# A change to a kernel

A Trainium2 kernel in Tile. Each change is traced through the code before it is run; then its result is given, and at the end why.

## The inputs

From the reference program:

~~~python
kernel_name = 'mk_seq_preln_d4_jaxref_r8_cfc5b4'
~~~

The reference program's inputs, by name, type and shape:

~~~text
L0_attn_x: float32 [1, 2048, 128]
L0_attn_Wqkv: float32 [384, 128]
L0_attn_bqkv: float32 [384]
L0_attn_Wo: float32 [128, 128]
L0_attn_bo: float32 [128]
L0_ffn_w1: float32 [128, 512]
L0_ffn_b1: float32 [512]
L0_ffn_w2: float32 [512, 128]
L0_ffn_b2: float32 [128]
L1_attn_Wq: float32 [128, 16, 64]
L1_attn_bq: float32 [16, 64]
L1_attn_Wk: float32 [128, 16, 64]
L1_attn_bk: float32 [16, 64]
L1_attn_Wv: float32 [128, 16, 64]
L1_attn_bv: float32 [16, 64]
L1_attn_Wo: float32 [16, 64, 128]
L1_attn_bo: float32 [128]
L1_ffn_w_gate: int32 [384, 128]
L1_ffn_w_up: int32 [384, 128]
L1_ffn_w_down: int32 [128, 384]
L2_attn_Wp: float32 [128, 128]
L2_attn_bp: float32 [128]
L2_attn_Wq: float32 [128, 128]
L2_attn_bq: float32 [128]
L2_attn_Wk: float32 [128, 128]
L2_attn_bk: float32 [128]
L2_attn_Wv: float32 [128, 128]
L2_attn_bv: float32 [128]
L2_attn_Wo: float32 [128, 128]
L2_attn_bo: float32 [128]
L2_ffn_router_w: float32 [128, 8]
L2_ffn_router_b: float32 [8]
L2_ffn_expert_w: float32 [8, 128, 128]
L2_ffn_expert_b: float32 [8, 128]
L3_attn_Wk: float32 [32, 128]
L3_attn_Wv: float32 [32, 128]
L3_attn_Wq: float32 [32, 128]
L3_attn_Wo: float32 [128, 32]
L3_attn_ckw: float32 [32, 4]
L3_attn_ckb: float32 [32]
L3_attn_cvw: float32 [32, 4]
L3_attn_cvb: float32 [32]
L3_attn_cqw: float32 [32, 4]
L3_attn_cqb: float32 [32]
L3_attn_mW1: float32 [32, 32]
L3_attn_mW2: float32 [32, 32]
L3_attn_aW: float32 [32, 128]
L3_attn_ab: float32 [32]
L3_attn_eW: float32 [32, 128]
L3_attn_eb: float32 [32]
L3_attn_tW: float32 [32, 128]
L3_attn_tb: float32 [32]
L3_attn_norm_g: float32 [128]
L3_attn_gW: float32 [128, 128]
L3_attn_gb: float32 [128]
L3_ffn_gate_w: float32 [8, 128]
L3_ffn_gate_b: float32 [8]
L3_ffn_w1: float32 [8, 128, 176]
L3_ffn_b1: float32 [8, 176]
L3_ffn_w3: float32 [8, 128, 176]
L3_ffn_b3: float32 [8, 176]
L3_ffn_w2: float32 [8, 176, 128]
L3_ffn_b2: float32 [8, 128]
L3_ffn_sw1: float32 [128, 176]
L3_ffn_sb1: float32 [176]
L3_ffn_sw3: float32 [128, 176]
L3_ffn_sb3: float32 [176]
L3_ffn_sw2: float32 [176, 128]
L3_ffn_sb2: float32 [128]
~~~

## The kernel

This version passes the check below. Parts that the changes do not touch are left out, as marked.

~~~python
from contextlib import ExitStack
import numpy as np
import concourse.bass as bass
import concourse.tile as tile
from concourse import mybir
from concourse._compat import with_exitstack
from concourse.masks import make_identity
F32 = mybir.dt.float32
F32R = mybir.dt.float32r
I32 = mybir.dt.int32
BF = mybir.dt.bfloat16
AF = mybir.ActivationFunctionType
# ... lines 13 to 20 left out
def f32(ap):
    return ap.bitcast(F32)
def f32r(ap):
# ... lines 24 to 35 stand in the diff
        self.cur = None
        self.held = [None, None]
        self.bank = 0
# ... lines 39 to 53 stand in the diff
        except StopIteration:
            y = None
            s.gens.pop(0)
            if not s.gens:
                self.streams.remove(s)
        self.cur = None
        s.free = y == FREE
# ... lines 61 to 87 stand in the diff
        free = [(self.bank + 1 + i) % n for i in range(n) if self.held[(self.bank + 1 + i) % n] is None]
        if s is None:
            b = free[0]
        else:
            b = free[0] if free else s.bank
            if s.bank is not None:
                self.held[s.bank] = None
            s.bank = b
            self.held[b] = s
        self.bank = b
# ... lines 98 to 100 left out
    def more_banks(self, name):
        t = [self.ps_s.tile([128, 1024], F32, tag="s", name=f"{name}{i}") for i in range(2)]
        self.late = [t[i][:, 512 * k:512 * k + 512] for i in range(2) for k in range(2)]
        self.held += [None] * 4
    def fewer_banks(self):
        self.held = self.held[:2]
        self.bank = 0
    def split(self, hi, lo, src, act=False):
        nc = self.nc
        if act:
            nc.scalar.copy(hi, src)
        else:
            nc.vector.tensor_copy(hi, src)
        nc.vector.tensor_tensor(lo, src, f32(hi), ALU.subtract)
    def load_split(self, pool, stage, src, n, name, tag="wraw"):
        nc = self.nc
        hi = pool.tile([128, n], F32R, name=name + "_hi")
        lo = pool.tile([128, n], F32R, name=name + "_lo")
        for o in range(0, n, 512):
# ... lines 120 to 122 left out
            self.split(hi[:, o:o + m], lo[:, o:o + m], raw[:, :m], act=True)
# ... lines 124 to 130 left out
    def g_ln(self, xt, n, pool, hi, lo, xf=None, xbufs=1, act=True, q=""):
# ... lines 132 to 143 left out
        nc.gpsimd.tensor_tensor(rs[:, :n], rs[:, :n], self.cneg[:, :n], ALU.pow)
# ... lines 145 to 151 left out
        for i in range(n):
            nc.tensor.transpose(pt[:, i * 128:(i + 1) * 128], xh[:, i, :], self.ident)
        yield HOLD
        if xf is not None:
            nc.scalar.copy(xf[:, :w], pt[:, :w])
            nc.vector.tensor_copy(hi, pt[:, :w])
            nc.vector.tensor_tensor(lo, xf[:, :w], f32(hi), ALU.subtract)
        else:
            self.split(hi, lo, pt[:, :w], act=act)
        yield
    def setup(self):
# ... lines 163 to 165 left out
        self.ps_s = ctx.enter_context(tc.tile_pool(name="ps_s", bufs=2, space=PSUM))
        self.ps_o = ctx.enter_context(tc.tile_pool(name="ps_o", bufs=1, space=PSUM))
# ... lines 168 to 174 stand in the diff
        nc.vector.memset(self.cpos, 0.5)
        self.x2d = d.tile([N, D], F32, name="x2d")
# ... lines 177 to 183 left out
    def layer0(self):
        nc, tc, I = self.nc, self.tc, self.I
        with ExitStack() as c:
# ... lines 187 to 189 left out
            xd = I["x"].rearrange("(h p) d -> p h d", p=128)
# ... lines 191 to 195 left out
            wqkv = self.load_split(pw, p2, I["p0w"][:, 0:384], 384, "wqkv")
            P0 = pw.tile([128, 396], F32, name="P0")
            nc.sync.dma_start(P0, I["p0"])
# ... lines 199 to 263 left out
            def front(g):
                for i in range(4):
                    yield from front_head(g, i)
                yield from front_shift(g)
            vaug = []
            for i in range(2):
# ... lines 270 to 272 left out
                vaug.append(va)
# ... lines 274 to 285 left out
            qkz = {}
            def stacks(p):
# ... lines 288 to 293 stand in the diff
                    yield from stack_part(p, S, xs, u)
                yield from spread(p, S)
# ... lines 296 to 318 left out
            def post(p, hf, ob):
                g = p // 2
                if hf == 0:
                    at[p] = p2.tile([128, 2, 16, 8], F32, tag="at", name=f"at{p}")
                pt = self.pm(f"ot{p}_{hf}")
                for i in range(4):
                    nc.tensor.transpose(pt[:, i * 128:(i + 1) * 128], ob[:, i * 128:(i + 1) * 128], self.ident)
                yield HOLD
                rc = p2.tile([128, 4, 4], F32, tag="rc", name=f"rc{p}_{hf}")
                pv = pt.rearrange("p (c q d) -> p c q d", c=4, q=4)
                nc.vector.reciprocal(rc, pv[:, :, :, 8])
                for a in range(2):
                    dst = at[p][:, a].rearrange("p (hf r c) d -> p hf c r d", hf=2, r=2)[:, hf]
                    nc.vector.tensor_tensor(dst, pv[:, :, 2 * a:2 * a + 2, 0:8], rc[:, :, 2 * a:2 * a + 2].unsqueeze(3).to_broadcast([128, 4, 2, 8]), ALU.mult)
                yield
                if hf == 0:
                    return
                pt = self.pm(f"att{p}")
                aT = p2.tile([128, 256], F32, tag="aT", name=f"aT{p}", bufs=1)
                for a in range(2):
                    nc.tensor.transpose(pt[:, a * 128:(a + 1) * 128], at[p][:, a].rearrange("p j d -> p (j d)"), self.ident)
                yield HOLD
                nc.vector.tensor_copy(aT, pt[:, :256])
                yield
                po = self.pm(f"po{p}")
                for a in range(2):
                    nc.tensor.matmul(po[:, a * 128:(a + 1) * 128], aT[:, a * 128:(a + 1) * 128], woT, start=True, stop=True)
                yield HOLD
                if g not in x1:
                    x1[g] = x0[g]
                    nc.gpsimd.tensor_tensor(x1[g], x1[g], bo.unsqueeze(1).to_broadcast([128, 4, 128]), ALU.add)
# ... lines 350 to 356 stand in the diff
                yield from self.g_ln(xt, 4, self.q2, xh[:, 0], xh[:, 1], act=False)
                hT = self.q1.tile([128, 4, 512], F32, tag="f_h", name=f"f_h{g}")
                for ch in range(4):
                    ph = self.pm(f"ph{g}_{ch}")
                    self.mm3(ph, (w1[0][:, ch * 128:(ch + 1) * 128], w1[1][:, ch * 128:(ch + 1) * 128]), (xh[:, 0], xh[:, 1]))
                    yield HOLD
                    nc.vector.tensor_scalar(hT[:, ch, :], ph, b1[:, ch:ch + 1], None, ALU.add)
                    yield
                hf = hT.rearrange("p c t -> p (c t)")
                nc.scalar.activation(hf, hf, AF.Gelu)
                nc.gpsimd.tensor_tensor(xt, xt, b2.unsqueeze(1).to_broadcast([128, 4, 128]), ALU.add)
                for _ in range(4):
                    yield
                py = self.pm(f"py{g}")
                for i in range(4):
                    for ch in range(4):
                        nc.tensor.matmul(py[:, i * 128:(i + 1) * 128], hT[:, ch, i * 128:(i + 1) * 128], w2[:, ch, :], start=(ch == 0), stop=(ch == 3))
                    yield HOLD
                nc.vector.tensor_tensor(xt, py.rearrange("p (i d) -> p i d", i=4), xt, ALU.add)
                yield
                r = 512 * g + 1
                if g < 3:
                    nc.sync.dma_start(self.x2d[r:r + 512, :].rearrange("(i p) d -> p i d", p=128), xt)
                else:
                    nc.sync.dma_start(self.x2d[r:r + 384, :].rearrange("(i p) d -> p i d", p=128), xt[:, 0:3])
                    nc.sync.dma_start(self.x2d[r + 384:N, :], xt[0:127, 3, :])
                    nc.sync.dma_start(self.x2d[0:1, :], xt[127:128, 3, :])
                yield from self.l1_prep(g, xt)
                if g == ORDER[2]:
                    yield from self.bound1(3)
                if g == ORDER[3]:
                    yield from self.queries(2, self.x2T)
                    yield from self.queries(3, self.x3T)
            pend = []
            def flush():
                while pend:
                    pend.pop(0)()
            def attention(p, obs=None):
                qz, kz = qkz[p]
                va = vaug[p % 2]
                step = self.step if obs is None else (lambda: None)
                new = []
                O = {}
                def av(hf, t, E):
                    if t == 0:
                        O[hf] = (self.ps_o, self.ps_t)[hf].tile([128, 512], F32, tag="ot"[hf], name=f"O{p}_{hf}")
                    for a in range(2):
                        for r in range(2):
                            o = (a * 2 + r) * 32
                            nc.tensor.matmul(O[hf][o:o + 32, :], va[:, a, t, :], E[a][:, r * 512:(r + 1) * 512], start=(t == 0), stop=(t == 15), tile_position=(0, o))
                    if t == 15:
                        ob = obs[hf] if obs else p2.tile([128, 512], F32, tag="ob", name=f"ob{p}_{hf}")
# ... lines 409 to 415 stand in the diff
                        for a in range(2):
                            ps = self.ps_s.tile([128, 1024], F32, tag="s", name=f"s{p}_{hf}_{t}_{a}")
                            for r in range(2):
                                o = (a * 2 + r) * 32
                                nc.tensor.matmul(ps[:, r * 512:(r + 1) * 512], f32r(kz[o:o + 25, t, :]), f32r(qz[o:o + 25, 8 * hf + 4 * r:8 * hf + 4 * r + 4, :]), start=True, stop=True, tile_position=(o, 0))
                            e = p2.tile([128, 1024], F32, tag="E", name=f"E{p}_{hf}_{t}_{a}", bufs=5)
                            nc.scalar.activation(e, ps, AF.Exp, scale=ISQ8)
                            E.append(e)
# ... lines 424 to 426 left out
                        pend.append(lambda hf=hf, t=t, E=E: av(hf, t, E))
# ... lines 428 to 432 left out
            wqk = self.load_split(pw, p2, I["p0w"][:, 384:1408], 1024, "wqk")
            for _ in fr:
                pass
# ... lines 436 to 443 stand in the diff
                next(sp)
            for _ in front_shift(g0):
# ... lines 446 to 448 left out
            self.fewer_banks()
            for g in ORDER[1:]:
# ... lines 451 to 457 stand in the diff
            b1 = P1[:, 256:260]
# ... lines 459 to 477 stand in the diff
                            for a in range(2):
                                for r in range(2):
                                    o = (a * 2 + r) * 32
                                    h = 2 * pairs[k] + a
# ... lines 482 to 489 stand in the diff
        nc, tc = self.nc, self.tc
        with tc.tile_pool(name="rm", bufs=1) as pool, tc.For_i(0, 16, 1) as h:
# ... lines 492 to 495 left out
            for off, dst in ((0, qT), (8, kT)):
                for j in range(16):
                    pt = self.pm(f"rm_p{off}_{j}")
                    nc.tensor.transpose(pt[:8, :128], t[:, 0, j * 24 + off:j * 24 + off + 8], self.ident)
# ... lines 500 to 509 left out
            nc.tensor.transpose(pt[:16, :128], mm, self.ident)
# ... lines 511 to 513 left out
    def prep_pools(self, c):
# ... lines 515 to 518 left out
        nc.sync.dma_start(P2, self.I["p2"])
# ... lines 520 to 526 left out
        self.ready = [-1] * NG
        self.carry1 = self.q1.tile([128, 2, 1], F32R, name="carry1")
        self.x3T = self.q1.tile([128, 2, 513], F32R, name="x3T")
    def weights1(self):
        nc, I = self.nc, self.I
        for half in range(2):
            for k, (o, s) in enumerate(((1024, 1.0), (0, 0.125))):
# ... lines 534 to 539 stand in the diff
                self.split(w[:, 0], w[:, 1], raw)
                yield
                for j in range(2):
                    nc.sync.dma_start(self.WQK[4 * half:4 * half + 4, :, 2 * k + j, :].rearrange("q p c -> p q c"), f32(w)[:, j].rearrange("p (q c) -> p q c", q=4))
                yield
        for half in range(2):
# ... lines 546 to 551 stand in the diff
            nc.sync.dma_start(self.WV[half], f32(w))
            yield
# ... lines 554 to 584 left out
    def l1_prep(self, g, xt):
# ... lines 586 to 598 left out
        xq = (xT[:, 0, 0:512], xT[:, 1, 0:512])
        for hf in range(2):
# ... lines 601 to 606 stand in the diff
                o = slice(1 + 128 * i, 129 + 128 * i)
                self.mm3(pv, (xT[:, 0, o], xT[:, 1, o]), (f32r(wv[:, 0]), f32r(wv[:, 1])))
                yield HOLD
                vs = self.q2.tile([128, 512], F32, tag="kh", name=f"vs{g}_{i}_{hf}")
# ... lines 611 to 613 left out
            for p in range(4 * hf, 4 * hf + 4):
# ... lines 615 to 618 left out
                self.ready[g] = p
# ... lines 620 to 657 left out
    def general_attention(self):
        nc, tc, I = self.nc, self.tc, self.I
        att = self.dram.tile([N, 1024], F32, name="g_att")
        with tc.tile_pool(name="gp1", bufs=1) as p1:
            P3 = p1.tile([128, 1152], F32, name="g_P3")
            nc.sync.dma_start(P3, I["p3"])
            for hd in range(16):
# ... lines 665 to 679 left out
                with tc.For_i(0, 16, 1) as sc:
# ... lines 681 to 695 left out
                    nc.vector.reciprocal(m[:, 5:6], m[:, 4:5])
                    ET = p1.tile([128, 2048], F32, tag="g_ET", name=f"g_ET{hd}")
                    for t in range(4):
                        pt = self.pm(f"g_t{hd}_{t}")
                        for j in range(4):
                            o = 512 * t + 128 * j
                            nc.tensor.transpose(pt[:, 128 * j:128 * j + 128], E[:, o:o + 128], self.ident)
# ... lines 703 to 709 left out
            with tc.For_i(0, 16, 1) as sc:
# ... lines 711 to 715 left out
                for p in range(8):
                    pt = self.pm(f"g_at{p}")
                    nc.tensor.transpose(pt[:, :128], a[:, 0, 128 * p:128 * p + 128], self.ident)
# ... lines 719 to 724 left out
    def l1_block(self, b, seq, early=False):
        nc = self.nc
        p2 = self.a2
# ... lines 728 to 733 stand in the diff
        S = {}
        def fin(p):
            s = S.pop(p)
            ob, es = s["ob"], s["es"].rearrange("p (a t s) -> p a t s", a=2, t=tt)
            dn = self.pm(f"dn{b}_{p}")
            for a in range(2):
                for k in range(tt):
                    nc.tensor.matmul(dn[64 * a:64 * a + 64, :w], self.ones, es[:, a, k], start=(k == 0), stop=(k == tt - 1), tile_position=(0, 64 * a))
            yield HOLD
            rc = p2.tile([128, 512], F32, tag="rc", name=f"rc1{b}_{p}", bufs=1)
            nc.vector.reciprocal(rc[:, :w], dn[:, :w])
            yield
            nc.vector.tensor_tensor(ob[:, :w], ob[:, :w], rc[:, :w], ALU.mult)
            yield
            yield
            acc = self.pm(f"acc{b}_{p}")
            for i in range(nt):
                nc.tensor.matmul(acc[:, 128 * i:128 * i + 128], ob[:, 128 * i:128 * i + 128], self.wo1[:, p, :], start=True, stop=True)
            yield HOLD
            nc.vector.tensor_tensor(x3[:, :nt], acc[:, :w].rearrange("p (i d) -> p i d", i=nt), x3[:, :nt], ALU.add)
        def av(p, ts, E):
# ... lines 755 to 758 left out
            for k, t in enumerate(ts):
                for a in range(2):
                    nc.tensor.matmul(s["O"][64 * a:64 * a + 64, :w], s["v"][t // 4][:, t % 4, 64 * a:64 * a + 64], Ev[:, a, k], start=(n + k == 0), stop=(n + k == 15), tile_position=(0, 64 * a))
# ... lines 762 to 765 left out
            elif m == 1:
                nc.vector.tensor_tensor(s["es"], s["E"], E, ALU.add)
            elif m + 1 == pool[0] if pool else False:
                s["E"] = E
            elif m in pool:
# ... lines 771 to 774 left out
                nc.vector.tensor_tensor(s["es"], s["es"], E, ALU.add)
            if n + tt == 16:
                s["ob"] = p2.tile([128, 512], F32, tag="on", name=f"on{b}_{p}")
# ... lines 778 to 785 stand in the diff
            if p not in S:
                qq = p2.tile([128, 3, 512], F32, tag="qq", name=f"qq{b}_{p}")
# ... lines 788 to 792 left out
                S[p] = dict(qq=qq, n=0, v={}, k={}, O=(self.ps_t if alt else self.ps_o).tile([128, 512], F32, tag="t" if alt else "o", name=f"O1{b}_{p}"),
                            es=p2.tile([128, 1024], F32, tag="es", name=f"es{b}_{p}"))
            s = S[p]
            qq = s["qq"]
            for t in ts:
                u = t // 4
                if u not in s["v"]:
                    while self.ready[u] < p:
                        self.turn()
                    kd = p2.tile([128, 2, 512], F32, tag="kd", name=f"kd{b}_{p}_{u}", bufs=3)
                    vt = p2.tile([128, 4, 128], F32, tag="vt", name=f"vt{b}_{p}_{u}", bufs=3)
# ... lines 804 to 806 left out
            ps = self.ps_s.tile([128, 2, 512], F32, tag="s", name=f"s1{b}_{p}_{ts[0]}")
            for k, t in enumerate(ts):
# ... lines 809 to 815 left out
                for a in range(2):
                    h = slice(64 * a, 64 * a + 64)
                    nc.tensor.matmul(ps[:, a, o], f32r(kd[h, a, c]), f32r(qq[h, 2, :w]), start=False, stop=True, tile_position=(64 * a, 0))
            E = p2.tile([128, 1024], F32, tag="E", name=f"E1{b}_{p}_{ts[0]}", bufs=5)
            nc.scalar.activation(E, ps.rearrange("p a s -> p (a s)"), AF.Exp, bias=self.nshift)
            self.step()
            if prev is not None:
# ... lines 823 to 826 left out
        self.drain_queue("fin")
        return x3
    def select(self, b, x3):
        nc = self.nc
        r0, w = BLOCKS[b]
        nt = w // 128
        xg = self.a2.tile([128, 4, 128], F32, tag="xg", name=f"xg{b}", bufs=1)
        nc.sync.dma_start(xg[:, :nt], self.x3g[r0:r0 + w, :].rearrange("(i p) d -> p i d", p=128))
        nc.vector.copy_predicated(x3[:, :nt], self.gmask.unsqueeze(2).to_broadcast([128, nt, 128]), xg[:, :nt])
    def layer1_on(self, prep):
        nc, tc, I = self.nc, self.tc, self.I
        with ExitStack() as c:
            pw = c.enter_context(tc.tile_pool(name="a1w", bufs=1))
            self.a2 = c.enter_context(tc.tile_pool(name="a1p2", bufs=2))
            P3 = pw.tile([128, 1152], F32, name="P3")
            nc.sync.dma_start(P3, I["p3"])
# ... lines 843 to 845 left out
            nc.vector.memset(self.ones, 1.0)
            self.tw = c.enter_context(tc.tile_pool(name="tw", bufs=1))
# ... lines 848 to 863 stand in the diff
            for b in range(len(BLOCKS)):
                self.select(b, x3)
                if getattr(self, "upto", 99) == 1:
# ... lines 867 to 885 stand in the diff
        nc.sync.dma_start(T, I["p4"])
        SC = float(np.float32(1.0 / 127.0))
        hi, lo = tw.tile([128, 768], F32R, name="wgu_hi"), tw.tile([128, 768], F32R, name="wgu_lo")
        self.WD = tw.tile([128, 384], F32, name="WD")
        for j in range(3):
# ... lines 891 to 896 stand in the diff
            yield
            if j < 2:
                nc.vector.tensor_scalar(wf[:, :384], wf[:, :384], SC, None, ALU.mult)
                self.split(hi[:, c], lo[:, c], wf[:, :384])
# ... lines 901 to 903 left out
        self.wgu = (hi, lo)
# ... lines 905 to 907 left out
        for nme, n in (("wp", 128), ("l2qkv", 384), ("we", 1024), ("kvq", 128), ("aet", 96), ("gW", 128)):
            hi, lo = tw.tile([128, n], F32R, name=nme + "_hi"), tw.tile([128, n], F32R, name=nme + "_lo")
            for c in range(0, n, 512):
# ... lines 911 to 916 stand in the diff
            split.append((hi, lo))
            o += n
        self.wp, self.wqkv, self.we, self.wkvq, self.waet, self.wg3 = split
        self.w13d = self.dram.tile([14, 128, 4, 128], F32, name="w13d")
        for q in range(0, 14, 2):
# ... lines 922 to 927 stand in the diff
            for s in range(2):
                for k in range(2):
# ... lines 930 to 940 left out
        ident = self.ident
# ... lines 942 to 945 left out
        for o in (64, 96):
            nc.gpsimd.tensor_copy(self.KI[:, :, o:o + 32], ident[0:32, 0:32].unsqueeze(1).to_broadcast([32, 4, 32]))
        nc.gpsimd.tensor_copy(self.QI[:, :, 64:96], ident[0:32, 0:32].unsqueeze(1).to_broadcast([32, 4, 32]))
        self.HI, self.EE = [], []
        for i in range(2):
# ... lines 951 to 954 left out
            self.EE.append(t2)
            for o in (64, 96):
                nc.gpsimd.tensor_copy(t[96:128, o:o + 32], ident[96:128, 96:128])
            self.HI.append(t)
# ... lines 959 to 961 left out
    def tail_setup(self):
# ... lines 963 to 965 left out
        st["s1"] = t2.tile([128, 32], F32, tag="stk1", name="stk1_init", bufs=3)
        st["s2"] = t2.tile([128, 32], F32, tag="stk2", name="stk2_init", bufs=3)
        st["w2n"] = t2.tile([64, 32], F32, tag="w2n", name="w2n_init")
        nc.gpsimd.memset(st["s1"], 0.0)
        nc.gpsimd.memset(st["s2"], 0.0)
        nc.gpsimd.tensor_copy(st["s1"][96:128, :], self.W("mW1T")[96:128])
        nc.gpsimd.tensor_copy(st["s2"][96:128, :], self.W("mW2T")[96:128])
        nc.gpsimd.tensor_copy(st["w2n"][32:64, :], self.W("mW2")[32:64])
    def tail(self, b, x3):
# ... lines 975 to 985 stand in the diff
        hi = self.t1.tile([128, 256], F32R, tag="xTh" + q, name=self.nm("xTh"), bufs=m)
        lo = self.t1.tile([128, 256], F32R, tag="xTl" + q, name=self.nm("xTl"), bufs=m)
        xf = self.t1.tile([128, 256], F32, tag="xTf" + q, name=self.nm("xTf")) if f else None
        return xf, hi[:, :w], lo[:, :w]
    def rotated(self, r0, x3):
        nc, p2 = self.nc, self.t2
        wgu, wd, xpT, xpw, x4d = self.wgu, self.wd, self.xpT, self.xpw, self.x4d
        _, hi, lo = self.xparts(2, "a")
        yield from self.g_ln(x3, 2, p2, hi, lo, q="a")
        h = p2.tile([128, 3, 256], F32, tag="big", name=f"h3_{r0}")
        for ch in range(3):
            pg = self.pm(f"pg{r0}_{ch}")
            for k in range(2):
                c = slice(384 * k + 128 * ch, 384 * k + 128 * ch + 128)
                self.mm3(pg[:, 256 * k:256 * k + 256], (wgu[0][:, c], wgu[1][:, c]), (hi, lo))
            yield HOLD
            th = p2.tile([128, 256], F32, tag="th", name=f"th{r0}_{ch}")
# ... lines 1003 to 1007 left out
        py = self.pm(f"pd{r0}")
# ... lines 1009 to 1012 left out
        nc.vector.tensor_tensor(x3, py[:, :256].rearrange("p (i d) -> p i d", i=2), x3, ALU.add)
        nc.sync.dma_start(x4d[r0:r0 + 256, :].rearrange("(i p) d -> p i d", p=128), x3)
        if r0 == 0:
            nc.sync.dma_start(x4d[N:N + 1, :], x3[0:1, 0, :])
        yield
        _, hi, lo = self.xparts(2, "a")
        yield from self.g_ln(x3, 2, p2, hi, lo, q="a")
        pp = self.pm(f"pxp{r0}")
        self.mm3(pp[:, :256], self.wp, (hi, lo))
# ... lines 1022 to 1046 left out
    def local_attention(self, r0, i0, n):
# ... lines 1048 to 1052 left out
        x5 = p2.tile([128, 2, 128], F32, tag="x5", name=f"x5_{i0}", bufs=9)
# ... lines 1054 to 1056 left out
        s = p1.tile([128, 2, 3, 16], F32, tag="s2", name=f"s2_{i0}")
# ... lines 1058 to 1131 left out
    def top1(self, i0, n, x5):
        nc, p2, we = self.nc, self.t2, self.we
        xf, hi, lo = self.xparts(n, "a", True)
        yield from self.g_ln(x5, n, p2, hi, lo, xf=xf, q="a")
        pr = self.pm(f"pr{i0}")
        for i in range(n):
            nc.tensor.matmul(pr[:, 8 * i:8 * i + 8], xf[:, 128 * i:128 * i + 128], self.W("rw"), start=True, stop=True)
# ... lines 1139 to 1171 left out
    def memory_in(self, i0, n, x6):
        nc, p1, p2 = self.nc, self.t1, self.t2
        st, HI, EE, KI, QI, ident = self.st, self.HI, self.EE, self.KI, self.QI, self.ident
# ... lines 1175 to 1178 left out
        _, hi, lo = self.xparts(n, "m")
        yield from self.g_ln(x6, n, p2, hi, lo, q="m")
# ... lines 1181 to 1190 left out
        kvq = p2.tile([128, 256], F32, tag="kvq", name=f"kvq{i0}")
# ... lines 1192 to 1212 left out
        cc = p2.tile([128, 256], F32, tag="cc", name=f"cc{i0}")
# ... lines 1214 to 1238 left out
        nc.vector.tensor_tensor_scan(cc[:, :w], dec[:, :w], ce[:, :w], 0.0, ALU.mult, ALU.add)
        yield
        R1 = p2.tile([128, 4, 64], F32, tag="R1", name=f"R1_{i0}")
        LK = p2.tile([128, 4, 64], F32, tag="LK", name=f"LK{i0}")
        for q in range(0, nch, 4):
# ... lines 1244 to 1249 left out
            nc.vector.tensor_tensor(R1[:, q:q + m, :], pv[:, :, 0:64], ch(cc)[:, q:q + m, :], ALU.mult)
            yield HOLD
            for o, src in ((0, ce), (32, cc)):
                nc.vector.tensor_tensor(LK[:, q:q + m, o:o + 32], pv[:, :, 64:96], ch(src)[:, q:q + m, 63:64].to_broadcast([128, m, 32]), ALU.mult)
            yield
        RT = p2.tile([32, 256], F32, tag="RT", name=f"RT{i0}")
        SQ = p2.tile([128, 4, 64], F32, tag="SQ", name=f"SQ{i0}")
        nc.gpsimd.tensor_tensor(SQ[0:32, :nch, :], ch(kvq[0:32]), ch(kvq[0:32]), ALU.mult)
        pgt = self.pm(f"pgt{i0}")
        for i in range(n):
            c = slice(128 * i, 128 * i + 128)
            self.mm3(pgt[:, c], (hi[:, c], lo[:, c]), self.wg3)
        yield HOLD
        gt = p2.tile([128, 2, 128], F32, tag="gt", name=f"gt{i0}")
        nc.vector.tensor_tensor(gt[:, :n], pgt[:, :w].rearrange("p (i d) -> p i d", i=n), self.W("gb").unsqueeze(1).to_broadcast([128, n, 128]), ALU.add)
        yield
        return kvq, ce, cc, R1, LK, SQ, RT, gt
    def memory(self, i0, n, x6, kvq, ce, cc, R1, LK, SQ, RT, gt):
        nc, p2 = self.nc, self.t2
        st, HI, EE, ident, sel4 = self.st, self.HI, self.EE, self.ident, self.W("sel4")
        nch = 2 * n
# ... lines 1271 to 1276 stand in the diff
            nm = f"_{i0}_{q}"
            pz = self.ps_t.tile([128, 512], F32, tag="t", name="pz" + nm)
            hI = HI[k]
            Z = pz[96:128, 0:64]
            nc.tensor.matmul(Z, s1[96:128, :], kvq[96:128, cs], start=True, stop=True, tile_position=(96, 96))
# ... lines 1282 to 1287 left out
            nc.vector.tensor_tensor(hI[96:128, 0:64], Z, sg[96:128], ALU.mult)
            yield FREE
            P = pz[32:64, 64:128]
            nc.tensor.matmul(P, s2[96:128, :], hI[96:128, 0:64], start=True, stop=True, tile_position=(96, 32))
            nc.vector.tensor_tensor(sp[96:128], Z, hI[96:128, 0:64], ALU.subtract)
            nc.vector.scalar_tensor_tensor(sp[96:128], sp[96:128], 1.0, sg[96:128], ALU.add, ALU.mult)
            nc.scalar.activation(SQ[64:96, q, :], hI[96:128, 0:64], AF.Square)
            yield FREE
            e = EE[k]
            nc.vector.tensor_tensor(e[32:64], P, kvq[32:64, cs], ALU.subtract)
            yield FREE
            dh = pz[96:128, 128:192]
            nc.tensor.matmul(dh, w2n[32:64, :], e[32:64], start=True, stop=True, tile_position=(32, 96))
# ... lines 1301 to 1304 left out
            nc.tensor.matmul(pz[:, 384:416], hI, ident[:, 96:128], start=True, stop=True)
            yield FREE
            nc.tensor.transpose(pz[0:64, 256:384], e, ident)
            nc.tensor.matmul(pz[0:64, 192:196], SQ[:, q, :], sel4, start=True, stop=True)
            LH = p2.tile([128, 64], F32, tag="LH", name="LH" + nm)
            for o, src in ((0, ce), (32, cc)):
# ... lines 1311 to 1318 left out
            nc.gpsimd.tensor_tensor(g[:, 1:2], g[:, 0:1], self.cneg[0:64, 0:1], ALU.pow)
            yield FREE
            nc.vector.tensor_scalar(g[:, 2:3], g[:, 1:2], 1.0, -0.2, ALU.min, ALU.mult)
            nc.vector.tensor_scalar(s1[0:64, :], pz[0:64, 352:384], g[:, 2:3], None, ALU.mult)
            nc.vector.tensor_scalar(s2[0:64, :], pz[0:64, 288:320], g[:, 2:3], None, ALU.mult)
            yield FREE
            nc.tensor.matmul(pz[64:128, 416:448], LK[:, q, :], s1, start=True, stop=True, tile_position=(0, 64))
            nc.tensor.matmul(pz[64:128, 448:480], LH, s2, start=True, stop=True, tile_position=(0, 64))
            nc.tensor.matmul(pz[32:64, 480:512], s2, LH[:, 32:64], start=True, stop=True, tile_position=(0, 32))
# ... lines 1328 to 1330 left out
            nw = p2.tile([64, 32], F32, tag="w2n", name="w2n" + nm)
            nc.vector.tensor_copy(n1[64:128, :], pz[64:128, 416:448])
# ... lines 1333 to 1343 stand in the diff
        nm = f"_{i0}_{q}"
        pr = self.pm("prt" + nm)
        z = pr[96:128, 0:64]
        nc.tensor.matmul(z, s1, R1[:, q, :], start=True, stop=True, tile_position=(0, 96))
        yield HOLD
        hq = p2.tile([128, 64], F32, tag="hq", name="hq" + nm)
        nc.scalar.activation(hq[96:128], z, AF.Tanh, scale=0.5)
        yield HOLD
        nc.vector.scalar_tensor_tensor(hq[96:128], hq[96:128], 1.0, z, ALU.add, ALU.mult)
        yield HOLD
        nc.tensor.matmul(pr[:, 64:128], hI[96:128, :], hq[96:128], start=True, stop=True, tile_position=(96, 0))
        yield HOLD
        R2 = p2.tile([128, 64], F32, tag="R2", name="R2" + nm)
        nc.vector.tensor_tensor(R2, pr[:, 64:128], cc[:, cs], ALU.mult)
        yield HOLD
        nc.tensor.matmul(pr[0:32, 128:192], s2, R2, start=True, stop=True, tile_position=(0, 0))
        yield HOLD
        nc.scalar.mul(RT[:, cs], pr[0:32, 128:192], 0.5)
        yield
    def top2(self, i0, n, x7, RT, gt):
# ... lines 1364 to 1368 left out
        for i in range(n):
            c = slice(128 * i, 128 * i + 128)
            nc.tensor.matmul(po[:, c], RT[:, c], self.W("l3wo")[0:32], start=True, stop=True)
# ... lines 1372 to 1377 left out
        nc.gpsimd.tensor_tensor(ss[:, :n], ss[:, :n], self.cneg[:, :n], ALU.pow)
        nc.vector.tensor_tensor(gt[:, :n], gt[:, :n], self.W("ng").unsqueeze(1).to_broadcast([128, n, 128]), ALU.mult)
# ... lines 1380 to 1387 left out
        xf, hi, lo = self.xparts(n, "e", True)
        yield from self.g_ln(x7, n, p2, hi, lo, xf=xf, q="e")
# ... lines 1390 to 1397 left out
        rw = p2.tile([128, 2, 9], F32, tag="rw", name=f"rw{i0}")
# ... lines 1399 to 1407 left out
        nc.vector.tensor_tensor(rw[:, :n, 0:8], oh[:, :n], en, ALU.mult)
        nc.vector.memset(rw[:, :n, 8:9], 1.0)
# ... lines 1410 to 1412 left out
        for i in range(n):
            nc.tensor.transpose(pt[:9, 128 * i:128 * i + 128], rw[:, i, :], self.ident)
# ... lines 1415 to 1420 left out
        yield HOLD
        nc.vector.tensor_tensor(x7[:, :n], x7[:, :n], pb[:, :w].rearrange("p (i d) -> p i d", i=n), ALU.add)
# ... lines 1423 to 1429 stand in the diff
        w2a, w2r = self.w2a, self.W("w2r")
        order = [c for q in qs for c in [9 + q, 2 * q] + ([2 * q + 1] if q < 4 else [])]
        pre = {}
# ... lines 1433 to 1438 left out
        def hidden(m, bcol, out):
# ... lines 1440 to 1442 left out
            for k in range(2):
                self.mm3(pa[:m, 256 * k:256 * k + w], (f32r(ws[:, 2 * k, :m]), f32r(ws[:, 2 * k + 1, :m])), (hi, lo))
# ... lines 1445 to 1457 left out
        for q in qs:
# ... lines 1459 to 1461 left out
            for j, ex in enumerate(es):
# ... lines 1463 to 1466 left out
                for i in range(n):
                    c = slice(128 * i, 128 * i + 128)
                    nc.tensor.matmul(po[:, c], ha[:, c], w2a[:, ex, :], start=True, stop=False)
                    nc.tensor.matmul(po[:, c], hb[rr, c], w2r[rr, 128 * q:128 * q + 128], start=False, stop=True, tile_position=(64 * j, 0))
                    yield HOLD
                for i in range(n):
                    c = slice(128 * i, 128 * i + 128)
                    nc.vector.scalar_tensor_tensor(x7[:, i, :], po[:, c], rw[:, i, ex:ex + 1], x7[:, i, :], ALU.mult, ALU.add)
                yield
        done.append(h)
        if len(done) == 2:
            nc.sync.dma_start(self.out[128 * i0:128 * (i0 + n), :].rearrange("(i p) d -> p i d", p=128), x7[:, :n])
# ... lines 1479 to 1486 stand in the diff
    def add(cls, **kw):
        for k, n in kw.items():
            cls.at[k] = (cls.total, n)
            cls.total += n
P4.add(bp=1, l2b=384, l2wo=128, l2bo=128, rw=8, rb=8, eb=128, cw=4, cb=1, aetb=1,
# ... lines 1492 to 1494 left out
def layers_kernel(ctx: ExitStack, tc: tile.TileContext, I, out: bass.AP, upto=99):
    k = Kern(ctx, tc, I, out)
# ... lines 1497 to 1506 left out
def bc(v):
    v = np.asarray(v).reshape(1, -1)
    return np.broadcast_to(v, (128, v.shape[1]))
def layouts(i):
    L = {}
    L["x"] = i["L0_attn_x"].reshape(N, D)
    sgn = np.ones((128, 1), np.float32)
    ml = np.zeros((128, 1), np.float32)
    W = i["L0_attn_Wqkv"]
    b = i["L0_attn_bqkv"]
    wqk = np.zeros((128, 8, 128), np.float32)
    bqk = np.zeros((128, 8), np.float32)
    for jj in range(2):
        for base, off, lo in ((0, 0, 16), (32, 8, 8)):
# ... lines 1521 to 1550 left out
    def put(name, a, r0=0):
# ... lines 1552 to 1563 left out
    kvq = ["k", "v", "q", "k"]
# ... lines 1565 to 1588 left out
        o, _ = P4.at["b" + n]
# ... lines 1590 to 1599 left out
    for r, col in ((0, 0), (32, 1), (96, 2), (64, 3)):
# ... lines 1601 to 1608 left out
def kernel(**inputs):
    import concourse.bacc as bacc
    from concourse.bass_utils import run_bass_kernel_spmd
    L = layouts({k: np.asarray(v) for k, v in inputs.items()})
    nc = bacc.Bacc("TRN2", target_bir_lowering=False, num_devices=1)
    I = {n: nc.dram_tensor(f"in_{n}_dram", a.shape, mybir.dt.from_np(a.dtype), kind="ExternalInput").ap() for n, a in L.items()}
# ... lines 1615 to 1619 left out
~~~

## The check

Each version is built for the chip and then run in the instruction-level simulator with its race detector on. The run must end, and the outputs must be finite and agree with the reference within bounds. A version can fail by a data race, a semaphore race, a deadlock, NaN or inf, wrong values, a read of memory that it has not written, or a refusal by the build. The simulator fills memory that was never written with NaN and refuses most reads of bytes that still belong to an earlier tile. Tile gives a tile its slot at its first write; tiles of one tag take their slots in the order in which the code first writes them, while other ready work may be reordered; a deadlock over slots is found when the kernel is built. The race detector takes semaphore waits and drains, with what follows from them, as order. Queue order serves between TensorE's matmuls and transposes, except in the row-tile case below; on another engine it does not order a compute instruction's write after an earlier compute instruction's read, whatever the distance. It also counts as data races, when nothing orders them, two engines on one PSUM bank and 32-partition quadrant, reads included; two matmuls from different row tiles of one tiling mode into one bank and quadrant; and two Pool instructions in which different Q7 cores both read or both write the same 16 partitions, the cores being counted from each operand's start partition. A wait on an engine's compute instruction covers its earlier compute instructions. Most reads of SBUF or PSUM bytes last written under another tensor's name are refused, padding included.

## Change 1, to the kernel above

~~~diff
--- before.py
+++ after.py
@@ -24,12 +24,32 @@
     return ap.bitcast(F32R)
 HOLD, FREE = 1, 2
 class Stream:
-    def __init__(self, gens, rate, queue):
-        self.gens, self.rate, self.queue = gens, rate, queue
-        self.credit, self.bank, self.free = 0.0, None, False
+    def __init__(self, gens, prio, queue):
+        self.gens, self.prio, self.queue = gens, prio, queue
+        self.ready, self.bank, self.free = 0.0, None, False
+class Engine:
+    def __init__(self, real, name, k):
+        self.real, self.name, self.k = real, name, k
+    def __getattr__(self, op):
+        f = getattr(self.real, op)
+        if op.startswith("dma"):
+            return f
+        def call(*a, **kw):
+            self.k.spend(self.name, op, a, kw)
+            return f(*a, **kw)
+        return call
+class Program:
+    def __init__(self, nc, k):
+        self.nc = nc
+        self.tensor, self.vector, self.scalar, self.gpsimd = (Engine(getattr(nc, e), e, k) for e in ("tensor", "vector", "scalar", "gpsimd"))
+    def __getattr__(self, name):
+        return getattr(self.nc, name)
 class Kern:
     def __init__(self, ctx, tc, I, out):
-        self.tc, self.nc, self.I, self.out = tc, tc.nc, I, out
+        self.tc, self.nc, self.I, self.out = tc, Program(tc.nc, self), I, out
+        self.clock = dict(tensor=0.0, vector=0.0, scalar=0.0, gpsimd=0.0)
+        self.now = 0.0
+        self.column = 0
         self.ctx = ctx
         self.uid = 0
         self.streams = []
@@ -39,15 +59,43 @@
     def nm(self, s):
         self.uid += 1
         return f"{s}_{self.uid}"
-    def add(self, gen, rate=1.0, queue=None):
+    def spend(self, engine, op, a, kw):
+        n = max([int(np.prod(x.shape[1:])) for x in a if hasattr(x, "shape")] + [1])
+        if engine == "tensor":
+            n = int(np.prod(a[0].shape[1:]))
+            col = kw.get("tile_position", (0, 0))[1]
+            fast = op == "matmul" and a[2].dtype == F32R and n >= 256
+            d = 25.0 if col != self.column else max(25.0, n * (1 if fast else 4) / 2.4)
+            self.column = col
+        elif engine == "vector":
+            d = 70.0 + n * (6.4 if op == "reciprocal" else 1.04)
+        elif engine == "scalar":
+            d = 60.0 + n * 0.83
+        else:
+            d = 100.0 + n * 2.1 + (500.0 if kw.get("op") == ALU.pow or ALU.pow in a else 0.0)
+        c, s = self.clock, self.cur
+        if s is not None:
+            start = s.ready
+        elif engine == "tensor":
+            start = c["scalar"] - 1000.0
+        else:
+            start = c["tensor" if engine == "scalar" else "scalar"]
+        c[engine] = max(c[engine], start) + d
+        if s is not None:
+            s.ready = c[engine] + LATENCY
+    def later(self, t=2200.0):
+        if self.cur is not None:
+            self.cur.ready = max(self.cur.ready, self.now + t)
+    def add(self, gen, queue, prio=1):
         for s in self.streams:
-            if queue is not None and s.queue == queue:
+            if s.queue == queue:
                 s.gens.append(gen)
                 return
-        self.streams.append(Stream([gen], rate, queue))
+        self.streams.append(Stream([gen], prio, queue))
+        self.streams[-1].ready = self.cur.ready if self.cur is not None else self.now
+    def can(self, s):
+        return s.bank is not None or s.free or any(h is None for h in self.held)
     def advance(self, s):
-        if s.bank is None and not s.free and all(h is not None for h in self.held):
-            return False
         self.cur = s
         try:
             y = next(s.gens[0])
@@ -61,27 +109,28 @@
         if y != HOLD and s.bank is not None:
             self.held[s.bank] = None
             s.bank = None
-        return True
     def step(self):
-        for s in list(self.streams):
-            s.credit = min(s.credit + s.rate, 3.0)
-            while s.credit >= 1.0 and s.gens and self.advance(s):
-                s.credit -= 1.0
+        self.now = max(self.now, self.clock["tensor"])
+        for s in sorted(self.streams, key=lambda s: s.prio):
+            if s.prio >= 5 and self.waiting("top") <= BEHIND:
+                continue
+            for _ in range(3):
+                if s not in self.streams or s.ready > self.now or self.clock["vector"] > self.now + 1500.0 or not self.can(s):
+                    break
+                self.advance(s)
     def turn(self):
-        for s in list(self.streams):
-            self.advance(s)
-    def drain(self, only=None):
-        while any(only is None or g in only for s in self.streams for g in s.gens):
+        self.now = max(self.now, self.clock["tensor"])
+        s = min((s for s in self.streams if self.can(s)), key=lambda s: (max(s.ready, self.now), s.prio))
+        self.now = max(self.now, s.ready)
+        self.advance(s)
+    def drain(self):
+        while self.streams:
             self.turn()
     def drain_queue(self, queue):
-        while any(s.queue == queue for s in self.streams):
+        while self.waiting(queue):
             self.turn()
     def waiting(self, queue):
         return sum(len(s.gens) for s in self.streams if s.queue == queue)
-    def rate(self, queue, rate):
-        for s in self.streams:
-            if s.queue == queue:
-                s.rate = rate
     def pm(self, name):
         s = self.cur
         n = len(self.held)
@@ -168,7 +217,7 @@
         self.ps_t = ctx.enter_context(tc.tile_pool(name="ps_t", bufs=1, space=PSUM))
         self.ps_m = ctx.enter_context(tc.tile_pool(name="ps_m", bufs=1, space=PSUM))
         self.ident = self.cst.tile([128, 128], F32, name="ident")
-        make_identity(nc, self.ident)
+        make_identity(tc.nc, self.ident)
         self.cneg = self.cst.tile([128, 4], F32, name="cneg")
         nc.vector.memset(self.cneg, -0.5)
         self.cpos = self.cst.tile([128, 16], F32, name="cpos")
@@ -288,6 +337,7 @@
                 g, q = p // 2, p % 2
                 xs = p2.tile([128, 2, 256], F32, tag="xs", name=f"xs{p}", bufs=1)
                 nc.sync.dma_start(xs, xTd[g][:, :, 256 * q:256 * q + 256])
+                self.later()
                 S = p1.tile([128, 8, 2, 128], F32R, tag="S", name=f"S{p}")
                 yield
                 for u in range(4):
@@ -350,7 +400,7 @@
                 xv = x1[g][:, 2 * (p % 2):2 * (p % 2) + 2, :]
                 nc.vector.tensor_tensor(xv, po[:, :256].rearrange("p (a d) -> p a d", a=2), xv, ALU.add)
                 if p % 2 == 1:
-                    self.add(ffn(g), 1.0, "ffn")
+                    self.add(ffn(g), "ffn", 2)
             def ffn(g):
                 xt = x1[g]
                 xh = self.q1.tile([128, 2, 512], F32R, tag="f_x", name=f"f_x{g}")
@@ -409,7 +459,7 @@
                         nc.vector.tensor_copy(ob, O[hf])
                         new.append(ob)
                         if p != pairs[0]:
-                            self.add(post(p, hf, ob), 1.0, "post")
+                            self.add(post(p, hf, ob), "post", 0)
                 for hf in range(2):
                     for t in range(16):
                         E = []
@@ -436,8 +486,8 @@
             self.more_banks("start")
             S = p1.tile([128, 8, 2, 128], F32R, tag="S", name="S_start")
             for gens in ([front_head(g0, 0), front_head(g0, 1)] + [stack_part(pairs[0], S, f32(xT0[g0])[:, :, 0:256], u) for u in range(4)], [front_head(g0, 2), front_head(g0, 3)]):
-                for g in gens:
-                    self.add(g)
+                for k, g in enumerate(gens):
+                    self.add(g, f"start{k}")
                 self.drain()
             sp = spread(pairs[0], S)
             for _ in range(4):
@@ -451,7 +501,7 @@
                 load_x(g)
                 for _ in front_norm(g):
                     pass
-                self.add(front(g), 3.0, "front")
+                self.add(front(g), "front", 0)
             P1 = self.q1.tile([128, 900], F32, name="P1")
             nc.sync.dma_start(P1, I["p1"])
             woT, bo = P1[:, 0:128], P1[:, 128:256]
@@ -459,19 +509,20 @@
             w2 = P1[:, 260:772].rearrange("p (c d) -> p c d", c=4)
             b2 = P1[:, 772:900]
             w1 = self.load_split(self.q1, p2, I["p1w"], 512, "w1")
-            self.add(self.weights1(), 0.5, "ffn")
+            self.add(self.weights1(), "ffn", 2)
             for i, p in enumerate(pairs):
                 if i + 1 < 8:
                     nxt = stacks(pairs[i + 1])
-                    self.add(nxt, 0.5)
+                    self.add(nxt, "stacks", 1)
                 obs = attention(p)
                 if i == 0:
                     self.drain_queue("front")
                 if i + 1 < 8:
-                    self.drain([nxt])
+                    self.drain_queue("stacks")
                 if i == 0:
                     flush()
                     rv = nc.values_load(fi[0:1, 0:1], min_val=0, max_val=1)
+                    clock = dict(self.clock)
                     with tc.If(rv > 0):
                         self.rowmax0(qkvd, m0, p1, p2)
                         for k in range(2):
@@ -482,8 +533,9 @@
                                     nc.sync.dma_start(qkz[pairs[k]][0][o + 24:o + 25], m0[h:h + 1, :].rearrange("a (j t) -> a j t", j=16))
                         attention(p, obs)
                         flush()
+                    self.clock = clock
                     for hf in range(2):
-                        self.add(post(p, hf, obs[hf]), 1.0, "post")
+                        self.add(post(p, hf, obs[hf]), "post", 0)
             flush()
             self.drain_queue("post")
     def rowmax0(self, qkvd, m0, p1, p2):
@@ -534,6 +586,7 @@
                 raw = self.q1.tile([128, 512], F32, tag="vs", name=self.nm("w1raw"))
                 w = self.q1.tile([128, 2, 512], F32R, tag="wvt", name=self.nm("w1s"))
                 nc.sync.dma_start(raw, I["p2w"][:, o + 512 * half:o + 512 * half + 512])
+                self.later()
                 yield
                 if s != 1.0:
                     nc.vector.tensor_scalar(raw, raw, s, None, ALU.mult)
@@ -546,6 +599,7 @@
             raw = self.q1.tile([128, 512], F32, tag="vs", name=self.nm("w1raw"))
             w = self.q1.tile([128, 2, 512], F32R, tag="wvt", name=self.nm("w1s"))
             nc.sync.dma_start(raw, I["p2w"][:, 2048 + 512 * half:2048 + 512 * half + 512])
+            self.later()
             yield
             self.split(w[:, 0], w[:, 1], raw)
             yield
@@ -601,6 +655,7 @@
             hc = slice(512 * hf, 512 * hf + 512)
             wv = self.q1.tile([128, 2, 512], F32, tag="wvt", name=f"wvt{g}_{hf}")
             nc.sync.dma_start(wv, self.WV[hf])
+            self.later()
             yield
             for i in range(4):
                 pv = self.pm(f"pv{g}_{i}_{hf}")
@@ -728,6 +783,8 @@
         r0, w = BLOCKS[b]
         nt, tt = w // 128, 512 // w
         g, qo = r0 // 512, r0 % 512
+        while b > 1 and self.rotated_to < BLOCKS[b - 1][0]:
+            self.turn()
         x3 = p2.tile([128, 4, 128], F32, tag="x3", name=f"x3{b}")
         nc.sync.dma_start(x3[:, :nt], self.x2d[r0:r0 + w, :].rearrange("(i p) d -> p i d", p=128))
         nc.gpsimd.tensor_tensor(x3[:, :nt], x3[:, :nt], self.bo1.unsqueeze(1).to_broadcast([128, nt, 128]), ALU.add)
@@ -778,8 +835,7 @@
                 nc.scalar.copy(s["ob"][:, :w], s["O"][:, :w])
                 if pool:
                     nc.vector.tensor_tensor(s["es"], s["es"], s["esp"], ALU.add)
-                last = fin(p)
-                self.add(last, 1.0, "fin")
+                self.add(fin(p), "fin", 0)
         prev = None
         for p, ts in seq:
             rows = slice(128 * p, 128 * p + 128)
@@ -848,16 +904,17 @@
             t0, t1 = [12, 13, 14, 15] + list(range(8)), list(range(8, 12))
             seq = [(p, [t]) for ts in (t0, t1) for p in (0, 1) for t in ts]
             seq += [(p, [t]) for p in range(2, 8) for t in t0 + t1]
-            self.rate("ffn", RATE[0])
-            self.add(self.tail_weights(), RATE[0], "ffn")
+            self.add(self.tail_weights(), "ffn", 2)
             x3 = self.l1_block(0, seq, True)
             self.drain()
             for _ in self.bound1(4):
                 pass
             prep.close()
             rv = nc.values_load(self.gmask[0:1, 0:1], min_val=0, max_val=1)
+            clock = dict(self.clock)
             with tc.If(rv > 0):
                 self.general_attention()
+            self.clock = clock
             self.t1 = c.enter_context(tc.tile_pool(name="tp1", bufs=1))
             self.t2 = c.enter_context(tc.tile_pool(name="tp2", bufs=2))
             self.tail_setup()
@@ -867,19 +924,13 @@
                     r0, w = BLOCKS[b]
                     nc.sync.dma_start(self.out[r0:r0 + w, :].rearrange("(i p) d -> p i d", p=128), x3[:, :w // 128])
                 else:
-                    self.add(self.tail(b, x3), RATE[0], "tail")
+                    self.add(self.tail(b, x3), "tail", 2)
                 if b + 1 < len(BLOCKS):
                     m = 512 // BLOCKS[b + 1][1]
                     x3 = self.l1_block(b + 1, [(p, list(range(t, t + m))) for p in range(8) for t in range(0, 16, m)])
                 else:
                     self.more_banks("late")
-            k = 0
-            while self.streams:
-                k += 1
-                chain = any(s.queue in ("tail", "mem") for s in self.streams)
-                for s in list(self.streams):
-                    if not chain or not s.queue.startswith("top") or k % LATE == 0:
-                        self.advance(s)
+            self.drain()
     def tail_weights(self):
         nc, I, tw, q1, q2 = self.nc, self.I, self.tw, self.q1, self.q2
         T = self.T = tw.tile([128, P4.total], F32, name="T")
@@ -891,6 +942,7 @@
             raw = q1.tile([128, 512], I32, tag="vs", name=f"WI{j}")
             c = slice(384 * j, 384 * j + 384)
             nc.sync.dma_start(raw[:, :384], I["p5"][:, c])
+            self.later()
             yield
             wf = q2.tile([128, 512], F32, tag="kh", name=f"WF{j}") if j < 2 else self.WD
             nc.vector.tensor_copy(wf[:, :384], raw[:, :384])
@@ -911,6 +963,7 @@
                 m = min(512, n - c)
                 raw = q1.tile([128, 512], F32, tag="vs", name=self.nm(nme + "_raw"))
                 nc.sync.dma_start(raw[:, :m], I["p4w"][:, o + c:o + c + m])
+                self.later()
                 yield
                 self.split(hi[:, c:c + m], lo[:, c:c + m], raw[:, :m])
                 yield
@@ -922,6 +975,7 @@
             raw = q1.tile([128, 512], F32, tag="vs", name=f"raw13_{q}")
             sp = q1.tile([128, 2, 512], F32R, tag="wvt", name=f"sp13_{q}")
             nc.sync.dma_start(raw.rearrange("p (q j c) -> p q j c", q=2, j=2), I["p6"][:, q:q + 2])
+            self.later()
             yield
             self.split(sp[:, 0], sp[:, 1], raw)
             yield
@@ -975,11 +1029,12 @@
         r0, w = BLOCKS[b]
         for o in range(0, w, 256):
             yield from self.rotated(r0 + o, x3[:, o // 128:o // 128 + 2])
+            self.rotated_to = r0 + o + 256
             for i0, n in SEGS[r0 + o]:
                 x5 = yield from self.local_attention(r0 + o, i0, n)
                 yield from self.top1(i0, n, x5)
                 m = yield from self.memory_in(i0, n, x5)
-                self.add(self.memory(i0, n, x5, *m), RATE[1], "mem")
+                self.add(self.memory(i0, n, x5, *m), "mem", 1)
     def xparts(self, n, q, f=False):
         w = 128 * n
         m = 2 if q == "e" else 1
@@ -1271,6 +1326,7 @@
         for q in range(nch):
             k = (2 * i0 + q) % 2
             while self.waiting("ret") > 1:
+                self.later(300.0)
                 yield FREE
             cs = slice(64 * q, 64 * q + 64)
             s1, s2, w2n = st["s1"], st["s2"], st["w2n"]
@@ -1333,11 +1389,12 @@
             nc.scalar.copy(n2[64:128, :], pz[64:128, 448:480])
             nc.scalar.copy(nw[32:64, :], pz[32:64, 480:512])
             st["s1"], st["s2"], st["w2n"] = n1, n2, nw
-            self.add(self.retrieve(i0, q, kvq, cc, R1, RT, s1, s2, hI), 1.0, "ret")
+            self.add(self.retrieve(i0, q, kvq, cc, R1, RT, s1, s2, hI), "ret", 3)
             yield FREE
         while self.waiting("ret"):
+            self.later(300.0)
             yield FREE
-        self.add(self.top2(i0, n, x6, RT, gt), RATE[2], "top")
+        self.add(self.top2(i0, n, x6, RT, gt), "top", 5)
     def retrieve(self, i0, q, kvq, cc, R1, RT, s1, s2, hI):
         nc, p2 = self.nc, self.t2
         cs = slice(64 * q, 64 * q + 64)
@@ -1423,7 +1480,7 @@
         yield
         done = []
         for h, qs in enumerate(([0, 2, 4], [1, 3])):
-            self.add(self.experts(h, qs, i0, n, x7, hi, lo, rw, done), RATE[2], f"top{h}")
+            self.add(self.experts(h, qs, i0, n, x7, hi, lo, rw, done), f"top{h}", 5)
     def experts(self, h, qs, i0, n, x7, hi, lo, rw, done):
         nc, p2 = self.nc, self.t2
         w = 128 * n
@@ -1479,8 +1536,8 @@
 BLOCKS = [(0, 512), (512, 512), (1024, 512), (1536, 256), (1792, 256)]
 SEGS = {0: [(0, 1)], 256: [(1, 2)], 512: [(3, 2)], 768: [(5, 2)], 1024: [(7, 2)], 1280: [(9, 2)], 1536: [(11, 2)], 1792: [(13, 2), (15, 1)]}
 ORDER = [3, 0, 1, 2]
-RATE = [0.7, 0.5, 0.5]
-LATE = 1
+LATENCY = 200.0
+BEHIND = 0
 class P4:
     at, total = {}, 0
     @classmethod
~~~

### Trace

1. The diff, in order.
 - `Stream` gets `prio`, `ready`; `Engine` and `Program` wrap four engines so each call runs `spend`.
 - `add`, `advance`, `step`, `turn`, `drain` are rewritten, and `can` is new. Emission order changes; instructions do not.
 - `make_identity(tc.nc, ...)` takes the bare object.
 - `self.later()` follows stream DMAs. The queues gain names: "start{k}", "front", "stacks", "ffn", "post", "fin", "tail", "mem", "ret", "top".
 - The clocks are saved and restored around the two `tc.If` blocks.
 - `l1_block` waits on `self.rotated_to`; `tail` sets it.
 - The final loop becomes `self.drain()`. `RATE` and `LATE` go; `LATENCY` and `BEHIND` come.
 - No line that gives a tile its shape, tag, operand or bank is altered.

2. Are the wrappers legal? `Engine.__getattr__` fires only for names that are not instance fields; `real`, `name` and `k` are set. `call` passes `*a, **kw` through, so operands are unchanged. `nc.sync` and `values_load` fall to `Program.__getattr__`. For a printed matmul, `a[0]` is the output and `a[2]` the moving operand, e.g. `nc.tensor.matmul(pz[64:128, 448:480], LH, s2, ...)`. Every printed `tile_position` is a pair, else (0, 0) is the default. `ALU.pow in a` only compares. The matmuls inside `mm3` are left out. Nothing printed breaks here.

3. Can `turn` find no stream? `can` is true for any stream with a bank, with `free`, or when any `held` entry is None. If both banks are held, their holders have `bank is not None`, so `min` has a candidate. `drain` and `drain_queue` call it only with streams present. Closed for these two callers.

4. Can a spinning stream starve the rest? `memory` spins on `while self.waiting("ret") > 1`. Without a time push, prio 1 would beat "ret" at prio 3 for ever. `self.later(300.0)` sets `ready = now + 300`, so a "ret" with an earlier key is picked, and `now = max(now, s.ready)` moves on. The second spin has the same line. These loops end.

5. Start phase: six streams, start0 to start5, with `more_banks("start")` giving 2 + 4 = 6 banks. In the second group the names start0 and start1 are fresh, since `drain` removed the old ones. `fewer_banks` follows when every bank is free. `stack_part` reads `xT0[g0]`, whose writer is left out; `front_norm` for the other groups runs to its end before `front` is added, so a writer ahead of these streams is consistent.

6. `pm` outside a stream uses `free[0]`, which fails if both banks are held. At i = 0, before the `If`, "front" and "stacks" are drained and "post" is not yet filled (`if p != pairs[0]`). Only `weights1` remains, whose printed lines take no bank. Before `general_attention`, `self.drain()` empties all streams. Inside the first `If`, `step` is a no-op lambda, so no stream instruction lands in the branch. Closed.

7. "stacks" against "front": `stacks(pairs[1])` belongs to the first group, already normalised; `pairs[2]` is added at i = 1, after `drain_queue("front")`. The drain of "stacks" equals the old drain of `nxt`, as that queue holds one generator.

8. `x2d`: `l1_block(0)` reads rows 0 to 511 at once. Row 0 comes from group 3 and rows 1 to 511 from group 0, the first two in `ORDER`. Their `ffn` generators stand behind `weights1`. Is group 0 stored before that read? Group 0's `ffn` is added around i = 4, and about three attention passes remain, each with 32 trips of three `self.step()` calls and up to three advances a stream in each call. Some ninety trips exceed the generators ahead by a wide margin. Very probably closed, by count rather than by a guarding line.

9. `x3` in `a2` with two buffers: block b reuses the slot of block b-2. `while b > 1 and self.rotated_to < BLOCKS[b - 1][0]` gives 512 for b = 2, 1024 for b = 3 and 1536 for b = 4, the ends of blocks 0, 1 and 2. `rotated_to` is set after each `rotated`, whose last printed use of `x3` is the store and norm. So all readers are emitted before the new first write. The name has no printed initial value; it is first read at b = 2, after 128 trips of block 1 have run the tail at prio 2, and the first rotation lasts a few dozen yields.

10. "top" slots. `if s.prio >= 5 and self.waiting("top") <= BEHIND: continue` also holds back "top0" and "top1" when no `top2` is queued. `xparts(n, "e", True)` has two buffers for hi and lo, read by `experts`. If `top2` of segment j+2 writes hi before `experts` of j emitted its last reads, its PSUM source bank stays taken, and a later `experts` tile in that bank would wait behind it: a slot cycle.

11. Does that lag occur? `experts` of j advances while `top2` of j+1 is open, then again beside `top2` of j+2, up to three advances a `step` call each. `turn`, used in `drain_queue("fin")` and the final `drain`, does not apply the gate, so idle experts with old `ready` values run whenever others wait. x5 has nine buffers for nine segments, so the residual never recycles. The lengths of `top2` and `hidden` are left out, so the lag cannot be counted. The hazard stays open but unshown.

12. Does the tail outrun memory through `gt` (two buffers)? `memory` has prio 1 against the tail's 2, and a tail segment carries rotation, attention, routing and `memory_in`, longer than a four-chunk chain. `top2` is admitted as soon as it is queued. Unlikely.

13. Data races: every access is still traced, so Tile derives the waits from the new order, except between TensorE's matmuls and transposes, where queue order serves outside the row-tile case.

14. Weighing: no certain fault. The riskiest new access is the "e" hi/lo write of a third `top2` ahead of deferred experts, which would be a deadlock at build. Against it stand the ungated `turn` and prompt admission of `top2`; the `x3` guard closes the sister case. The forecast is a pass, with deadlock as the main alternative.

Verdict before the run: it passes the check (chance of passing: 60 in 100).

### Result

The version passed the check.

## Why change 1 passed

A near version deadlocked:

~~~text
DeadlockException: Deadlock detected!
Tile x32_13104 (needed by I-13105, InstDMACopy from kernel.py::787) is waiting for a slot of tag 'x3' of pool 'a1p2' (bufs=2); all of that tag's slots are held by x30_7055, x31_11304.
Tile wst_780_16164 (needed by I-16165, InstDMACopy from kernel.py::1490) is waiting for a slot of tag 'wst0' of pool 'tp2' (bufs=2); all of that tag's slots are held by wst_752_15373, wst_753_15376.
Tile wst_792_16201 (needed by I-16202, InstDMACopy from kernel.py::1490) is waiting for a slot of tag 'wst1' of pool 'tp2' (bufs=2); all of that tag's slots are held by wst_756_15386, wst_757_15389.
[cut]
~~~

From that version to this one:

~~~diff
--- before.py
+++ after.py
@@ -784,4 +784,6 @@
         nt, tt = w // 128, 512 // w
         g, qo = r0 // 512, r0 % 512
+        while b > 1 and self.rotated_to < BLOCKS[b - 1][0]:
+            self.turn()
         x3 = p2.tile([128, 4, 128], F32, tag="x3", name=f"x3{b}")
         nc.sync.dma_start(x3[:, :nt], self.x2d[r0:r0 + w, :].rearrange("(i p) d -> p i d", p=128))
@@ -1028,4 +1030,5 @@
         for o in range(0, w, 256):
             yield from self.rotated(r0 + o, x3[:, o // 128:o // 128 + 2])
+            self.rotated_to = r0 + o + 256
             for i0, n in SEGS[r0 + o]:
                 x5 = yield from self.local_attention(r0 + o, i0, n)
~~~

The place that broke in the near version was `x3`: pool `a1p2` has bufs=2 and one tile per block, while the new scheduler decides how late each block's tail is emitted. Tile's slot rule, shown by the message, decides: a third tile of the tag needs a slot whose earlier tile's uses can all finish.

The near version lacked `while b > 1 and self.rotated_to < BLOCKS[b - 1][0]` and `self.rotated_to = r0 + o + 256`. Its build reports that `x32_13104` waits for tag 'x3' while `x30_7055` and `x31_11304` hold both slots. Likely, the load of block 2 was written before the last `rotated` call on block 0's tile, whose readers then came behind it and could not release the slot. The message names the waiting tiles, not that reader; the `wst0` and `wst1` waits are likely consequences.

With the lines, block 2 turns the streams until `rotated_to` reaches 512. Since `rotated` is the printed consumer of `x3` in `tail`, every use of block 0's tile is then emitted before the next first write. Blocks 3 and 4 wait for 1024 and 1536 in the same way. The near version stops while building, so no program reaches a chip.

The trace in hindsight. Step 9 decided it: it found the two slots, the guard and the values 512, 1024 and 1536, which recount correctly. Step 1 has one slip, which bears on nothing: of the ten queue names that it says are gained, only "start{k}" and "stacks" are new, and the other eight stand in the removed lines too. Step 14 ranked the "e" hi/lo tiles as riskiest and called `x3` the sister case; the near run shows `x3` was the one that broke. The pass settles the doubts of steps 10, 11 and 12 at build for this emission order, and the unguarded `x2d` order of step 8 in the run, as far as the values agree. Steps 8 and 12 rested on estimated stream lengths, and step 11 left its lag uncounted, with lines of `top2` and `hidden` left out; step 9's "few dozen yields" and the unprinted initial value of `rotated_to` were also guesses or unseen.

To carry over. When a new scheduler changes how late a stream's instructions are emitted, check for each tile handed to that stream that its last use is written before the tag's slot is claimed again, and look for a line that enforces it.
